# A change to a kernel

A Trainium2 kernel in raw Bass. Each change is traced through the code before it is run; then its result is given, and at the end why.

## The inputs

From the reference program:

~~~python
kernel_name = 'mk_early_fusion_embed_d1_tok_img768_r4_a48635'
~~~

The reference program's inputs, by name, type and shape:

~~~text
x: float32 [64, 3, 64, 64]
x_txt: int32 [64, 32]
fside_BS_position: float32 [64, 32]
fside_BS_age: float32 [64, 32]
itok_BS_0_3: int32 [64, 32]
L0_tok_gamma: float32 [768]
L0_tok_beta: float32 [768]
L0_tok_W_proj: float32 [192, 768]
L0_tok_b_proj: float32 [192]
L0_txt_token_emb: float32 [8000, 192]
L0_txt_seg_emb: float32 [4, 192]
L0_txt_w_age: float32 [1, 191]
L0_txt_b_age: float32 [1, 191]
L0_txt_w0_age: float32 [1, 1]
L0_txt_b0_age: float32 [1, 1]
L0_txt_w_abs: float32 [1, 191]
L0_txt_b_abs: float32 [1, 191]
L0_txt_w0_abs: float32 [1, 1]
L0_txt_b0_abs: float32 [1, 1]
L0_txt_alpha_age: float32 []
L0_txt_alpha_abs: float32 []
L0_txt_alpha_seg: float32 []
L0_attn_bm_in_w: float32 [384, 192]
L0_attn_bm_in_b: float32 [384]
L0_attn_bm_out_w: float32 [192, 192]
L0_attn_bm_out_b: float32 [192]
L0_attn_m_in_w: float32 [768, 192]
L0_attn_m_conv_w: float32 [384, 4]
L0_attn_m_conv_b: float32 [384]
L0_attn_m_xproj_w: float32 [44, 384]
L0_attn_m_dt_w: float32 [384, 12]
L0_attn_m_dt_b: float32 [384]
L0_attn_m_A_log: float32 [384, 16]
L0_attn_m_D: float32 [384]
L0_attn_m_out_w: float32 [192, 384]
L0_attn_ln_g: float32 [192]
L0_attn_ln_b: float32 [192]
L0_ffn_router_w: float32 [8, 192]
L0_ffn_Wg: float32 [8, 768, 192]
L0_ffn_Wu: float32 [8, 768, 192]
L0_ffn_Wd: float32 [8, 192, 768]
~~~

## The kernel

This version passes the check below. Parts that the changes do not touch are left out, as marked.

~~~python
from contextlib import ExitStack
import math
import concourse.bass as bass
from concourse import mybir
F32 = mybir.dt.float32
BF16 = mybir.dt.bfloat16
I32 = mybir.dt.int32
F16 = mybir.dt.float16
ALU = mybir.AluOpType
ACT = mybir.ActivationFunctionType
AX = mybir.AxisListType
B, L, LI, LT = 64, 48, 16, 32
D, DI, NS, R = 192, 384, 16, 12
KH = D // 2
PD = 768
CB = 8
NCH = B // CB
T = CB * L
NT = T // 128
NC = DI // 128
NG = 4
GN = NS // NG
UD = NG * NC
U2 = 2 * UD
NRING = 4
HALF = GN // 2
AHEAD = 2
KC = 3
EPS = 1e-5
E, HF = 8, 768
NTOK = B * L
NTT = NTOK // 128
NJ = 2 * NTT + E - 1
# ... lines 34 to 41 left out
class Steps:
    def __init__(self, sem, names):
        self.sem, self.names = sem, names.split()
    def after(self, name, turn):
        return len(self.names) * turn + self.names.index(name) + 1
def wait(eng, sem, value):
    if isinstance(value, int) and value <= 0:
        return
    eng.wait_ge(sem, value)
def build_mamba(nc, a, dram, ident, logits, sem):
    with ExitStack() as ctx:
        def sb(name, shape, dt=F32):
            return ctx.enter_context(nc.sbuf_tensor(name, shape, dt))
        def pb(name, shape, dt=F32):
            return ctx.enter_context(nc.psum_tensor(name, shape, dt))
# ... lines 57 to 61 left out
        w2t = sb("w2t", [128, NC, D])
# ... lines 63 to 73 left out
        alpha = sb("alpha", [128, 3])
        mask = sb("mask", [128, 1])
        am = sb("am", [128, 2])
        outb = dtw[0:1, 0:D]
        ln_g = sb("ln_g", [128, D])
# ... lines 79 to 84 stand in the diff
        ids = sb("ids", [128, 4], I32)
        taus = sb("taus", [128, 4])
        tok_rows = sb("tok_rows", [128, 2, D])
        seg_rows = sb("seg_rows", [128, 2, D])
        theta = sb("theta", [128, 2, 2, D])
        turns = sb("turns", [128, 2, 2, D])
        resid = sb("resid", [128, 2, 2, D])
# ... lines 92 to 94 left out
        pneg = sb("pneg", [128, 1])
# ... lines 96 to 99 left out
        h_new = sb("h_new", [128, NT, D])
        x1_new = sb("x1_new", [128, NT, D])
        xT = sb("xT", [KH + 1, 2, CB, L])
# ... lines 103 to 113 left out
        yg = sb("yg", [128, 2, NC, T])
        hb = sb("hb", [128, NT, D])
        hb_next = sb("hb_next", [128, NT, D])
        x1 = sb("x1", [128, NT, D])
# ... lines 118 to 126 left out
        outw = ring[0:KH, 2, :, :].rearrange("p n t -> p (n t)")[:, 0:2 * DI].rearrange("p (j o) -> p j o", j=2)
        bmoT = ring[0:KH, 3, :, :].rearrange("p n t -> p (n t)")[:, 0:2 * D].rearrange("p (j o) -> p j o", j=2)
# ... lines 129 to 133 left out
        py = pb("py", [128, 512])
# ... lines 135 to 144 left out
        set_act = sem("setup_act")
        patch_in = sem("patches_loaded")
        ids_in = sem("ids_loaded")
        rows_in = sem("rows_gathered")
        bc_out = sem("b_c_rows_stored")
        brep_in = [sem(f"b_spread{i}") for i in range(NG)]
        crep_in = [sem(f"c_spread{i}") for i in range(NG)]
# ... lines 152 to 154 left out
        scan_ok = sem("scan_done")
        hc_ok = sem("hc_ready")
# ... lines 157 to 162 stand in the diff
        x1_ok = sem("x1_kept")
        full = [sem(f"front{i}_filled") for i in range(2)]
        free = [sem(f"front{i}_freed") for i in range(2)]
# ... lines 166 to 168 left out
        img_sb = sem("image_evacuated")
        passes = {e: sem(f"passes_{e}") for e in ("SP", "Pool", "DVE")}
# ... lines 171 to 177 stand in the diff
        ds = Steps(sem("dir_act"), "silu x exp ln w")
        qv = Steps(sem("back_dve"), "stat aggr stat3 aggr3")
        qp = Steps(sem("back_pool"), "norm gain h2 x3")
        qa = Steps(sem("back_act"), "ln rs ln3 rs3")
        FJOBS = [("xT0", 1), ("xT1", 1)]
# ... lines 183 to 189 stand in the diff
        for i, (name, readers) in enumerate(FJOBS):
            b = i % 2
# ... lines 192 to 194 left out
        def job_start(pe, name, c):
            b, _, fr = JOB[name]
            wait(pe, free[b], nfree[b] * c + fr)
            return pf[b]
        def job_wait(eng, name, c):
            b, fu, _ = JOB[name]
            eng.wait_ge(full[b], nfull[b] * c + fu + 1)
            return pf[b]
        def job_read(eng, name, c):
            b, _, fr = JOB[name]
            eng.wait_ge(free[b], nfree[b] * c + fr + dict(FJOBS)[name])
        def jsem(name, which):
            return (full if which == "full" else free)[JOB[name][0]]
        QJ = 5
        def alone(eng):
            eng.sem_inc(passes[eng.engine.name], 1)
        def sp_load(sp, c):
            if not isinstance(c, int) or c > 0:
                wait(sp, fp.sem, fp.after("theta", c - 1))
                alone(sp)
                wait(sp, fv.sem, fv.after("pstat", c - 1))
# ... lines 216 to 218 left out
                wait(sp, rows_in, 64 * c)
                alone(sp)
            sp.dma_start(ids[:], a["ids"][bass.ds(c, 1)].rearrange("a p k -> p (a k)")).then_inc(ids_in, 16)
            sp.dma_start(taus[:], a["taus"][bass.ds(c, 1)].rearrange("a p k -> p (a k)")).then_inc(ids_in, 16)
            sp.dma_start(ptok[:], a["p_tok"][bass.ds(c, 1)].rearrange("a p k -> p (a k)")).then_inc(patch_in, 16)
# ... lines 224 to 230 stand in the diff
                gp.indirect_dma_start(seg_rows[:, t, :], None, a["seg_emb"], bass.IndirectOffsetOnAxis(ap=ids[:, 2 + t:3 + t], axis=0)).then_inc(rows_in, 16)
        def pool_keep(gp, c):
            gp.wait_ge(fv.sem, fv.after("x1", c))
            wait(gp, hb_ok, c)
            gp.tensor_tensor(hb_next[:], h_new[:], ln_b[:].unsqueeze(1).to_broadcast([128, NT, D]), ALU.add).then_inc(hb_next_ok, 1)
        def pool_kept(gp, c):
            gp.wait_ge(hb_next_ok, c + 1)
# ... lines 238 to 240 left out
        def act_keep(act, c):
            act.wait_ge(fv.sem, fv.after("x1", c))
            wait(act, qfree, QJ * (c - 1) + 2)
            act.activation(x1[:], x1_new[:], ACT.Copy).then_inc(x1_ok, 1)
        def pe_img(pe, c):
            pe.wait_ge(patch_in, 32 * c + 32)
            wait(pe, qfree, QJ * (c - 2) + 2)
            for k in range(PD // 128):
                mm = pe.matmul(pq[:, 0:D], pT[:, k, :], gw[:, k, :], start=(k == 0), stop=(k == PD // 128 - 1))
            mm.then_inc(img_ps, 1)
        def dve_patch_stats(v, c):
            v.wait_ge(patch_in, 32 * c + 32)
            wait(v, fv.sem, fv.after("paggr", c - 1))
# ... lines 254 to 256 left out
            v.wait_ge(fv.sem, fv.after("pstat", c))
            wait(v, fa.sem, fa.after("lnp", c - 1))
            alone(v)
            v.bn_aggr(pmv[:], pst[:].rearrange("p a k -> p (a k)")).then_inc(fv.sem, 1)
            v.wait_ge(fv.sem, fv.after("paggr", c))
            v.tensor_scalar(pneg[:], pmv[:, 0:1], -1.0, None, ALU.mult).then_inc(fv.sem, 1)
        def pool_phase(gp, c):
            gp.wait_ge(ids_in, 32 * c + 32)
            wait(gp, fa.sem, fa.after("lin", c - 1))
            alone(gp)
            wait(gp, fv.sem, fv.after("res3", c - 1))
# ... lines 268 to 276 left out
        def whole_turns(eng, c):
# ... lines 278 to 283 left out
            eng.wait_ge(fp.sem, fp.after("turn", c))
            alone(eng)
# ... lines 286 to 292 stand in the diff
            v.wait_ge(fv.sem, fv.after("res2", c))
            v.scalar_tensor_tensor(fl(resid), fl(turns), -C3, fl(resid), ALU.mult, ALU.add).then_inc(fv.sem, 1)
            v.wait_ge(fv.sem, fv.after("res3", c))
            for s in range(2):
                sh = math.pi / 2 if s == 0 else 0.0
                o = v.tensor_scalar(resid[:, s], resid[:, s], PI_IN - sh, -PI_IN - sh, ALU.min, ALU.max)
# ... lines 299 to 301 left out
        def act_sin(act, c):
            act.wait_ge(fv.sem, fv.after("paggr", c))
            wait(act, fv.sem, fv.after("img", c - 1))
            act.activation(prs[:, 0:1], pmv[:, 1:2], ACT.Ln, bias=eps[:]).then_inc(fa.sem, 1)
            act.wait_ge(fa.sem, fa.after("lnp", c))
            act.activation(prs[:, 1:2], prs[:, 0:1], ACT.Exp, scale=-0.5).then_inc(fa.sem, 1)
            act.preload_act_table_set("silu_and_others")
            act.wait_ge(fv.sem, fv.after("clamp", c))
            for s in range(2):
                o = act.activation(resid[:, s, :, 0:D - 1], resid[:, s, :, 0:D - 1], ACT.Sin, bias=halfpi[:] if s == 0 else 0.0)
            o.then_inc(fa.sem, 1)
            act.preload_act_table_set("natural_log_exp_and_others")
            act.activation(resid[:, :, :, D - 1:D], theta[:, :, :, D - 1:D], ACT.Copy).then_inc(fa.sem, 1)
        def dve_embed(v, c):
            v.wait_ge(img_ps, c + 1)
            wait(v, fv.sem, fv.after("img", c - 1))
            v.wait_ge(fv.sem, fv.after("pneg", c))
            v.scalar_tensor_tensor(img_t[:], proj_sum[:], pneg[:], pq[:, 0:D], ALU.mult, ALU.add).then_inc(img_sb, 1)
            v.wait_ge(img_sb, c + 1)
            v.wait_ge(fa.sem, fa.after("rsp", c))
# ... lines 322 to 341 stand in the diff
            v.wait_ge(fv.sem, fv.after("hstat", c))
            wait(v, fa.sem, fa.after("lnh", c - 1))
            wait(v, fv.sem, fv.after("x1", c - 1))
            alone(v)
# ... lines 346 to 351 stand in the diff
            act.wait_ge(fa.sem, fa.after("lnh", c))
            act.activation(hrs[:, 1, :], hrs[:, 0, :], ACT.Exp, scale=-0.5).then_inc(fa.sem, 1)
        def dve_x1(v, c):
            v.wait_ge(fa.sem, fa.after("rsh", c))
            v.wait_ge(fv.sem, fv.after("haggr", c))
            wait(v, x1_ok, c)
            if not isinstance(c, int) or c > 0:
                wait(v, full[JOB["xT1"][0]], nfull[JOB["xT1"][0]] * (c - 1) + JOB["xT1"][1] + 1)
# ... lines 360 to 362 left out
        def pe_xT(pe, c):
            pe.wait_ge(fv.sem, fv.after("x1", c))
            for k in range(2):
                p = job_start(pe, f"xT{k}", c)
                for t in range(NT):
                    mm = pe.transpose(p[0:KH, 128 * t:128 * t + 128], x1_new[:, t, k * KH:(k + 1) * KH], ident[:])
                mm.then_inc(jsem(f"xT{k}", "full"), 1)
        def act_xT(act, c):
            if not isinstance(c, int) or c > 0:
                wait(act, full[JOB[f"xz1_{2 * NC - 1}"][0]], nfull[JOB[f"xz1_{2 * NC - 1}"][0]] * (c - 1) + JOB[f"xz1_{2 * NC - 1}"][1] + 1)
                wait(act, full[JOB[f"xz1_{2 * NC - 2}"][0]], nfull[JOB[f"xz1_{2 * NC - 2}"][0]] * (c - 1) + JOB[f"xz1_{2 * NC - 2}"][1] + 1)
            for k in range(2):
                p = job_wait(act, f"xT{k}", c)
                act.activation(xT[0:KH, k, :, 0:LI], p[0:KH, 0:128].rearrange("p (b l) -> p b l", b=CB), ACT.Copy)
                o = act.activation(xT[0:KH, k, :, LI:L], p[0:KH, 128:T].rearrange("p (b l) -> p b l", b=CB), ACT.Copy)
                o.then_inc(jsem(f"xT{k}", "free"), 1)
# ... lines 379 to 384 stand in the diff
                    rows = KH + k
                    mm = pe.matmul(p[:, 0:T], wxz[0:rows, d, k, 128 * o:128 * o + 128], xT[0:rows, k].rearrange("p b l -> p (b l)"), start=(k == 0), stop=(k == 1))
                mm.then_inc(jsem(f"xz{d}_{o}", "full"), 1)
        def act_xz(act, c, d, tiles):
            e = 2 * c + d
            if tiles[0] >= NC:
                wait(act, gated, NC * (e - 2) + tiles[-1] - NC + 1)
            else:
                wait(act, dv.sem, dv.after("r", e - 1))
            for o in tiles:
                p = job_wait(act, f"xz{d}_{o}", c)
# ... lines 396 to 400 left out
                op.then_inc(jsem(f"xz{d}_{o}", "free"), 1)
        def pe_conv(pe, c, d, tiles):
            for o in tiles:
                job_read(pe, f"xz{d}_{o}", c)
                p = job_start(pe, f"cv{d}_{o}", c)
                for k in range(KC + 1):
                    at = k if d == 0 else 2 * KC - k
                    mm = pe.matmul(p[:, 0:T], tap_diag[:, o, k, :], xc[:, o, :, at:at + L], start=(k == 0), stop=(k == KC))
                mm.then_inc(jsem(f"cv{d}_{o}", "full"), 1)
        def act_conv(act, c, d):
            e = 2 * c + d
            p = job_wait(act, f"cv{d}_0", c)
            wait(act, dv.sem, dv.after("dt", e - 1))
            act.activation(ea[:, 0, :], p[:, 0:T], ACT.Identity, bias=cb[:, 0:1]).then_inc(jsem(f"cv{d}_0", "free"), 1)
# ... lines 415 to 423 left out
                    act.activation(u[:, d, o], p[:, 0:T], ACT.Silu, bias=cb[:, o:o + 1]).then_inc(jsem(f"cv{d}_{o}", "free"), 1)
# ... lines 425 to 430 left out
        def pe_bc(pe, c, d):
# ... lines 432 to 436 left out
            for i in range(NC):
                mm = pe.matmul(p[0:2 * NS + R, 0:T], xpw[:, i, :], u[:, d, i, :], start=(i == 0), stop=(i == NC - 1))
            mm.then_inc(jsem(f"bc{d}", "full"), 1)
# ... lines 440 to 443 left out
            act.activation(proj[:], p[0:2 * NS + R, 0:T], ACT.Copy).then_inc(jsem(f"bc{d}", "free"), 1)
# ... lines 445 to 458 left out
                pe.matmul(p[:, 0:T], dtw[2 * NS:2 * NS + R, 128 * o:128 * o + 128], proj[2 * NS:2 * NS + R, :], start=True, stop=True).then_inc(jsem(f"dt{d}_{o}", "full"), 1)
# ... lines 460 to 466 left out
                act.activation(dtu[:, d, o, :], p[:, 0:T], ACT.Identity, bias=dtb[:, o:o + 1]).then_inc(jsem(f"dt{d}_{o}", "free"), 1)
# ... lines 468 to 507 left out
        def unit(w):
            d, r = divmod(w, UD)
            o, ng = divmod(r, NG)
# ... lines 511 to 513 left out
        def act_decay(act, c, w):
            d, o, ng = unit(w)
# ... lines 516 to 528 left out
        def pool_input(gp, c, w):
            d, o, ng = unit(w)
# ... lines 531 to 537 left out
            gp.wait_ge(brep_in[ng], 16 * (e + 1))
            wait(gp, y_ok, U + 1 - NRING)
            wait(gp, scan_ok, 2 * (U - AHEAD) + 1)
            gp.tensor_tensor(ring[:, w % NRING], dtu[:, d, o, :].unsqueeze(1).to_broadcast([128, GN, T]), brep[:, ng], ALU.mult).then_inc(dbu_ok, 1)
        def dve_input(v):
            v.wait_ge(dv.sem, dv.after("dt", 0))
# ... lines 544 to 560 stand in the diff
            d, o, ng = unit(w)
            e, U = 2 * c + d, U2 * c + w
            if ng == 0:
                wait(pe, y_sb, NC * e + o)
            for i in range(GN):
                if i % HALF == 0:
                    pe.wait_ge(hc_ok, 2 * U + i // HALF + 1)
                mm = pe.matmul(py[:, 0:T], ident[:], ring[:, w % NRING, i, :], start=(ng == 0 and i == 0), stop=False)
            if ng == NG - 1:
                mm = pe.matmul(py[:, 0:T], skip_diag[:, o, :], u[:, d, o, :], start=False, stop=True)
            mm.then_inc(y_ok, 1)
        def act_y(act, c, d, o):
            wait(act, qfull, QJ * (c - 1) + 2)
            act.wait_ge(filled, 32)
            act.wait_ge(y_ok, U2 * c + UD * d + NG * (o + 1))
# ... lines 576 to 579 left out
        def pool_gate(gp, c, d, o):
# ... lines 581 to 587 left out
            op.then_inc(gated, 1)
        def pe_out(pe, c, tiles):
            pe.wait_ge(gated, NC * (2 * c + 2))
            wait(pe, qfree, QJ * c + tiles[0] // 2)
            for t in tiles:
                at = D * (t % 2)
                for i in range(2 * NC):
                    pe.matmul(pq[:, at:at + D], yg[:, i // NC, i % NC, 128 * t:128 * t + 128], w2t[:, i % NC, :], start=(i == 0), stop=False)
                mm = pe.matmul(pq[:, at:at + D], ones[0:1, :], outb[:], start=False, stop=True)
# ... lines 597 to 616 stand in the diff
            v.wait_ge(zs_ok, 2 * c + 2)
            v.wait_ge(y_ok, U2 * NCH)
            for lo, hi in ((0, LI), (LI, L)):
# ... lines 620 to 626 stand in the diff
                v.wait_ge(x1_ok, c + 1)
                wait(v, h2_out, 16 * c)
            v.wait_ge(qfull, QJ * c + tiles[0] // 2 + 1)
            n = len(tiles)
            v.tensor_tensor(h2[:, tiles[0]:tiles[0] + n, :], pf[tiles[0] // 2][:, 0:n * D].rearrange("p (t k) -> p t k", k=D), x1[:, tiles[0]:tiles[0] + n, :], ALU.add).then_inc(qfree, 1)
# ... lines 632 to 645 left out
        def dve_out(v, c, tiles):
# ... lines 647 to 651 left out
            v.tensor_tensor(h2[:, tiles[0]:tiles[0] + n, :], pq[:, 0:n * D].rearrange("p (t k) -> p t k", k=D), x1[:, tiles[0]:tiles[0] + n, :], ALU.add).then_inc(qfree, 1)
# ... lines 653 to 702 left out
        def sp_store(sp, c, what):
# ... lines 704 to 708 left out
            rows, src, done = (dram["out"], h2, h2_out) if what == "h2" else (dram["x3"][:, 0:D], x3, x3_out)
# ... lines 710 to 714 left out
        def pe_x3T(pe, c, k):
# ... lines 716 to 720 left out
            for t in range(NT):
                mm = pe.transpose(pt[0:KH, 128 * t:128 * t + 128], x3[:, t, k * KH:(k + 1) * KH], ident[:])
            mm.then_inc(qfull, 1)
        def act_x3T(act, c, k):
            act.wait_ge(qfull, QJ * c + 3 + k)
            if k == 0:
                act.wait_ge(fv.sem, fv.after("clamp", min(c + 2, NCH - 1) if isinstance(c, int) else c + 2))
            act.activation(x3T[:, k, :], (pf[k] if at_end(c) else pq)[0:KH, 0:T], ACT.Copy).then_inc(qfree, 1)
        def pe_router(pe, c):
            wait(pe, qfree, QJ * c + 4)
            for t in range(NT):
                for k in range(2):
                    mm = pe.matmul(pq[:, E * t:E * t + E], x3T[:, k, 128 * t:128 * t + 128], rw[:, k, :], start=(k == 0), stop=(k == 1))
            mm.then_inc(qfull, 1)
        def dve_router(v, c):
            v.wait_ge(qfull, QJ * c + QJ)
            v.tensor_copy(logits[:, bass.ds(NT * c, NT), :].rearrange("p t e -> p (t e)"), pq[:, 0:NT * E]).then_inc(qfree, 1)
# ... lines 738 to 754 left out
        ]
# ... lines 756 to 761 stand in the diff
            sp.dma_start(ids[:], a["ids"][0:1].rearrange("a p k -> p (a k)")).then_inc(ids_in, 16)
# ... lines 763 to 772 left out
        def pool_setup(gp):
            gp.memset(ones[:], 1.0)
            gp.memset(ident[:], 0.0).then_inc(set_pool, 1)
            gp.memset(spare, 0.0).then_inc(set_pool, 1)
            gp.wait_ge(set_pool, 2)
            gp.affine_select(out=ident[:], in_=ident[:], compare_op=ALU.not_equal, fill=1.0, base=0, pattern=[[-1, 128]], channel_multiplier=1).then_inc(set_pool, 1)
        def dve_setup(v):
# ... lines 780 to 798 left out
            v.tensor_scalar(am[:], alpha[:, 0:2], mask[:], None, ALU.mult)
# ... lines 800 to 805 stand in the diff
                    v.tensor_scalar(tap_diag[:, o, k, :], ident[:], cw[:, o, k:k + 1], None, ALU.mult)
        def dve_negate(v):
            v.wait_ge(set_act, 2)
            v.tensor_scalar(aneg[:], aneg[:], -1.0, None, ALU.mult).then_inc(set_dve, 1)
            v.wait_ge(set_dve, 4)
        def pe_fold_in(pe, some):
            for i in some:
                d, k, h = GROUPS[i]
                if i >= len(banks):
                    pe.wait_ge(set_act, group_out(i - len(banks)))
                for j in range(2):
                    mm = pe.matmul(banks[i % len(banks)][0:KH + k, 0:DI], bm_in[:, d, j, KH * k:KH * (k + 1) + k], inT[:, j, DI * h:DI * h + DI], start=(j == 0), stop=(j == 1))
                mm.then_inc(set_pe, 1)
        def group_out(i):
            return i + 3
        def act_fold_in(act, some):
            for i in some:
                d, k, h = GROUPS[i]
                act.wait_ge(set_pe, i + 2)
                act.activation(wxz[0:KH + k, d, k, DI * h:DI * h + DI], banks[i % len(banks)][0:KH + k, 0:DI], ACT.Copy).then_inc(set_act, 1)
        def pe_setup(pe):
# ... lines 827 to 831 left out
            for k in range(PD // 128):
                pe.matmul(pf[0][:, 0:D], betas[:, k, :], projT[:, k, :], start=(k == 0), stop=False)
# ... lines 834 to 840 stand in the diff
            act.preload_act_table_set("natural_log_exp_and_others")
            act.wait_ge(set_pe, 1)
            act.activation(proj_sum[:], pf[1][:, 0:D], ACT.Copy)
            act.activation(proj_bias[:], pf[0][:, 0:D], ACT.Copy).then_inc(set_act, 1)
# ... lines 845 to 869 stand in the diff
        BACK = {2: ["out01"], 3: ["out01_add"], 4: ["out2"], 5: ["out2_add"], 6: ["rs"], 7: ["h2_norm"], 11: ["h2"],
# ... lines 871 to 876 left out
        def plan(c, first, last, fetch):
            slots = [[] for _ in range(U2)]
            def put(stage, at, chunk, k):
                for w, names in stage.items():
                    if 0 <= at + w < U2:
                        slots[at + w] += [(s, chunk, k) for s in names]
# ... lines 883 to 891 left out
            taken = [[] for _ in range(U2)]
            for step in ("y_out", "gate"):
                for d in range(2):
                    for o in range(NC):
                        w = UD * d + NG * o + (TAKEN if step == "y_out" else GATES[d][o])
                        if w < U2:
# ... lines 898 to 909 stand in the diff
                put(FETCH, 0, c + 2, 0)
            if last:
                slots[UD + 2].append(("silu", c + 1, 0))
            else:
                put(FRONT, 0, c + 1, 0)
                put(DIR, UD, c + 1, 0)
# ... lines 916 to 935 left out
        def early():
            yield "pstat", 0, 0
            yield "phase", 0, 0
            yield "rows", 0, 0
            yield "turns", 0, 0
            yield "reduce", 0, 0
# ... lines 942 to 948 stand in the diff
            direction = list(in_order(DIR, 0, 0))
            yield from [step for step in direction if step[0] not in gates]
            yield "fold_out", 0, 0
            for which, at in SPREAD.items():
                for ng in range(NG):
                    if at + ng < 0:
                        yield "spread", 0, (0, ng, which)
            yield "input", 0, 0
            for w in range(1, AHEAD):
                yield "ahead", 0, w
            yield "decay", 0, 0
            yield from [step for step in direction if step[0] in gates]
            yield from in_order({w: DIR[w] for w in DIR if w < 0}, 0, 1)
# ... lines 962 to 967 stand in the diff
            return isinstance(c, int) and c == 0
        def at_end(c):
            return isinstance(c, int) and c == NCH - 1
# ... lines 971 to 974 left out
        def program(eng, steps):
            run(eng, steps, early())
            set_up(eng)
# ... lines 978 to 984 stand in the diff
            run(eng, steps, epilogue())
        @block.sync
        def _(sp):
# ... lines 988 to 998 left out
            sp.wait_ge(h2_out, 16 * NCH)
            sp.wait_ge(x3_out, 32 * NCH)
            sp.wait_ge(filled, 32)
        @block.gpsimd
        def _(gp):
# ... lines 1004 to 1018 left out
        def _(act):
            act_setup(act)
            program(act, {
                "rest": lambda e, c, k: act_rest(e),
# ... lines 1023 to 1028 stand in the diff
                "x2_out": lambda e, c, d: act_xz(e, c, d, (2,)),
                "z01_out": lambda e, c, d: act_xz(e, c, d, (3, 4)),
# ... lines 1031 to 1045 left out
        def _(v):
            dve_setup(v)
            program(v, {
                "pstat": lambda e, c, k: dve_patch_stats(e, c),
                "turns": lambda e, c, k: whole_turns(e, c) if at_start(c) else None,
# ... lines 1051 to 1056 stand in the diff
                "input": lambda e, c, k: dve_input(e),
                "scan": dve_scan,
                "out01_add": lambda e, c, k: dve_last_out(e, (0, 1)) if at_end(c) else dve_out(e, c, (0, 1)),
                "out2_add": lambda e, c, k: (dve_last_out(e, (2,)) if at_end(c) else dve_out(e, c, (2,)), dve_stat(e, c)),
# ... lines 1061 to 1064 left out
                "x3": lambda e, c, k: norm_x3(e, c) if at_end(c) else None,
                "logits": lambda e, c, k: dve_router(e, c),
            })
        @block.tensor
        def _(pe):
# ... lines 1070 to 1075 stand in the diff
                "x2": lambda e, c, d: pe_xz(e, c, d, (2,)),
                "z01": lambda e, c, d: pe_xz(e, c, d, (3, 4)),
                "z2": lambda e, c, d: pe_xz(e, c, d, (5,)),
                "conv0": lambda e, c, d: pe_conv(e, c, d, (0,)),
                "conv12": lambda e, c, d: pe_conv(e, c, d, (1, 2)),
                "bc": pe_bc,
# ... lines 1082 to 1089 stand in the diff
                "router": lambda e, c, k: pe_router(e, c),
            })
def build_experts(nc, a, dram, ident, logits, sem):
    with ExitStack() as ctx:
        def sb(name, shape, dt=F32):
            return ctx.enter_context(nc.sbuf_tensor(name, shape, dt))
        def pb(name, shape, dt=F32):
            return ctx.enter_context(nc.psum_tensor(name, shape, dt))
        w13 = sb("w13", [128, E, 2 * HF])
        rest = sb("rest", [128, 2, HF])
# ... lines 1100 to 1104 left out
        col = sb("col", [128, 128], F16)
# ... lines 1106 to 1113 left out
        tile_b = sb("tile_b", [128, NJ], F16)
# ... lines 1115 to 1133 left out
        slot = sb("slot", [128, 2, NTT], I32)
        in_tile = sb("in_tile", [128, 2, NTT], I32)
# ... lines 1136 to 1145 stand in the diff
        begun = sb("begun", [128, NJ, E])
        le = sb("le", [128, NJ, E])
        of_tile = sb("of_tile", [128, NJ, E])
        owner_f = sb("owner_f", [1, NJ])
        owner = sb("owner", [1, NJ], I32)
# ... lines 1151 to 1166 left out
        cnt = yps
        w_in = [sem(f"expert{e}_loaded") for e in range(E)]
        mk = sem("masks_made")
# ... lines 1170 to 1175 stand in the diff
        weights_out = sem("token_weights_stored")
        xs_in = [sem(f"slot_tile_loaded{b}") for b in range(2)]
# ... lines 1178 to 1192 left out
        def alone(eng):
            eng.sem_inc(passes[eng.engine.name], 1)
        block = ctx.enter_context(nc.Block())
        KT = HF // 128
# ... lines 1197 to 1225 left out
        def pe_gu(pe, j, b, n, e):
# ... lines 1227 to 1233 left out
            for lo, hi in pieces:
                for i in range(2):
                    rows = slice(64 * i, 64 * i + 64)
                    mm = pe.matmul(gate_up[i][:, lo:hi], xsT[rows, b, 1, :], rest[rows, b, lo:hi], start=False, stop=True)
# ... lines 1238 to 1246 left out
        def pe_hT(pe, j):
            pe.wait_ge(hid_ok, j + 1)
            wait(pe, ht_sb, j)
            for k in range(KT):
                mm = pe.transpose(hps[:, 128 * k:128 * k + 128], hid[:, 128 * k:128 * k + 128], ident[:])
# ... lines 1252 to 1256 left out
        def pe_down(pe, j, b, e):
            pe.wait_ge(ht_sb, j + 1)
            wait(pe, y_sb, j)
            for k in range(KT):
                mm = pe.matmul(yps[:, 0:D], hidT[:, b, 128 * k:128 * k + 128], wd[:, bass.ds(e, 1), k, :].rearrange("p a n -> p (a n)"), start=(k == 0), stop=(k == KT - 1))
# ... lines 1262 to 1288 left out
        def turn(v, op, name):
            op.then_inc(rv.sem, 1)
            v.wait_ge(rv.sem, rv.after(name, 0))
        def dve_route(v):
# ... lines 1293 to 1317 left out
            v.memset(carry_on[:], 1.0).then_inc(mk_v, 1)
            v.wait_ge(mk_v, 2)
            v.memset(carry_on[:, :, 0:1], 0.0)
            v.tensor_scalar(place[:, NJ:NJ + 1], spare_f[:], MIDDLE, None, ALU.add)
            v.tensor_scalar(upper[:], name_f[:], 0.0, None, ALU.is_ge).then_inc(mk_v, 1)
            v.wait_ge(mk_v, 3)
            v.tensor_tensor(name_f[:], name_f[:], upper[:], ALU.add).then_inc(mk_v, 1)
            v.wait_ge(mk_v, 4)
            v.tensor_copy(name_b[:], name_f[:]).then_inc(mk_v, 1)
# ... lines 1327 to 1341 left out
            turn(v, v.tensor_tensor(cand2[:], pick[:], slotmap[:].unsqueeze(1).to_broadcast([128, 2, NTT, E]), ALU.mult), "s")
            turn(v, v.tensor_reduce(slot_f[:], cand2[:], AX.X, ALU.add), "slots")
            turn(v, v.tensor_copy(slot[:], slot_f[:]), "slot")
            turn(v, v.tensor_scalar(in_tile[:], slot[:], 7, None, ALU.arith_shift_right), "in_tile")
            turn(v, v.tensor_scalar(at_row[:], slot[:], 127, None, ALU.bitwise_and), "at_row")
# ... lines 1347 to 1356 stand in the diff
            v.wait_ge(rt_t, 1)
            turn(v, v.tensor_scalar(empty[:], cnt[:, 0:NJ], 0.0, spare_f[:], ALU.is_equal, ALU.mult), "empty")
            turn(v, v.tensor_scalar(token[:], cnt[:, 0:NJ], 0.0, -1.0, ALU.is_gt, ALU.mult), "above")
            turn(v, v.tensor_tensor(token[:], cnt[:, 0:NJ], token[:], ALU.add), "token")
            turn(v, v.scalar_tensor_tensor(place[:, 0:NJ], token[:], MIDDLE, empty[:], ALU.add, ALU.add), "place")
# ... lines 1362 to 1375 left out
        def _(sp):
# ... lines 1377 to 1380 left out
            sp.dma_start(rest[:, 0, :], a["w13_rest"][:, 0, :]).then_inc(rest_in[0], 16)
# ... lines 1382 to 1401 left out
            sp.wait_ge(xs_in[1], 16 * ((NJ + 1) // 2))
        @block.gpsimd
        def _(gp):
# ... lines 1405 to 1425 left out
            def last(j, b, n, r):
                pool_y(gp, j - 1, 1 - b, n - 1 + b, (r - 1) % 4)
                pool_y(gp, j, b, n, r)
            all_tiles(gp, tile, last)
        @block.scalar
# ... lines 1431 to 1436 stand in the diff
                act_xT(act, j + 1, 1 - b)
                act_hT(act, j, b)
            def last(j, b, n, r):
# ... lines 1440 to 1443 left out
        def _(v):
# ... lines 1445 to 1453 left out
            def last(j, b, n, r):
# ... lines 1455 to 1458 left out
        def _(pe):
            pe.wait_ge(mk, 2)
            pe.wait_ge(rv.sem, rv.after("both", 0))
            pe.matmul(cnt[:, 0:NTT * E], tri[:], both[:].rearrange("p t e -> p (t e)"), start=True, stop=True)
            pe.matmul(cnt[:, NTT * E:2 * NTT * E], every[:], both[:].rearrange("p t e -> p (t e)"), start=True, stop=True).then_inc(rt_p, 1)
# ... lines 1464 to 1470 stand in the diff
            ahead = {}
# ... lines 1472 to 1494 left out
def fusion_block(nc, a, out):
    dram = {
        "x3": nc.dram_tensor("x3_scratch", [NTOK + 128, XW], F32, kind="Internal").ap(),
        "bc": nc.dram_tensor("b_c_rows", [2, 2 * NS, T], F32, kind="Internal").ap(),
        "out": out,
    }
    with ExitStack() as ctx:
        def sem(name):
            return ctx.enter_context(nc.semaphore(name))
        ident = ctx.enter_context(nc.sbuf_tensor("ident", [128, 128], F32))
# ... lines 1505 to 1507 left out
def lay_out(f):
    import numpy as np
    def rows(x, p):
# ... lines 1511 to 1516 left out
    row = lambda n: f[n].reshape(1, -1)
# ... lines 1518 to 1556 left out
~~~

## The check

Each version is built for the chip and then run in the instruction-level simulator with its race detector on. The run must end, and the outputs must be finite and agree with the reference within bounds. A version can fail by a data race, a semaphore race, a deadlock, NaN or inf, wrong values, a read of memory that it has not written, or a refusal by the build. The simulator fills memory that was never written with NaN and refuses most reads of bytes that still belong to an earlier tile. The race detector takes semaphore waits and drains, with what follows from them, as order. Queue order serves between TensorE's matmuls and transposes, except in the row-tile case below; on another engine it does not order a compute instruction's write after an earlier compute instruction's read, whatever the distance. It also counts as data races, when nothing orders them, two engines on one PSUM bank and 32-partition quadrant, reads included; two matmuls from different row tiles of one tiling mode into one bank and quadrant; and two Pool instructions in which different Q7 cores both read or both write the same 16 partitions, the cores being counted from each operand's start partition. A wait on an engine's compute instruction covers its earlier compute instructions. Most reads of SBUF or PSUM bytes last written under another tensor's name are refused, padding included.

## Change 1, to the kernel above

~~~diff
--- before.py
+++ after.py
@@ -79,6 +79,7 @@
         ln_b = sb("ln_b", [128, D])
         rw = sb("rw", [KH, 2, E])
         eps = sb("eps", [128, 1])
+        text_diag = sb("text_diag", [128, 3, 128])
         halfpi = sb("halfpi", [128, 1])
         ptok = sb("ptok", [128, PD])
         pT = sb("pT", [128, PD // 128, 128])
@@ -157,6 +158,7 @@
         y_ok = sem("states_summed")
         y_sb = sem("y_evacuated")
         gated = sem("y_gated")
+        last_gated = sem("last_y_gated")
         zs_ok = sem("gate_silu_done")
         hb_next_ok = sem("h_taken")
         hb_ok = sem("h_kept")
@@ -171,7 +173,8 @@
         h2_out = sem("h2_stored")
         filled = sem("slots_filled")
         x3_out = sem("x3_stored")
-        fv = Steps(sem("front_dve"), "pstat paggr pneg res1 res2 res3 clamp img txt1 txt2 txt3 hstat haggr x1")
+        fv = Steps(sem("front_dve"), "pstat paggr pneg res1 res2 res3 clamp img hstat haggr x1")
+        first_text = sem("first_text_summed")
         fp = Steps(sem("front_pool"), "scaled theta turn round")
         fa = Steps(sem("front_act"), "lnp rsp sin lin lnh rsh")
         dv = Steps(sem("dir_dve"), "m r dt")
@@ -183,7 +186,7 @@
         for d in range(2):
             x, z = ([(f"xz{d}_{NC * i + o}", 1) for o in range(NC)] for i in range(2))
             conv = [(f"cv{d}_{o}", 1) for o in range(NC)]
-            rest = [(f"bc{d}", 1)] + [(f"dt{d}_{o}", 1) for o in range(NC)]
+            rest = [(f"bc{d}", 1)] + [(f"dt{d}_{o}", 1) for o in range(NC)] + [("txt", 1)] * d
             FJOBS += x + conv + rest + z
         JOB = {}
         nfull, nfree = [0, 0], [0, 0]
@@ -224,7 +227,10 @@
             sp.dma_start(pT[:].rearrange("p k t -> p (k t)"), a["p_T"][bass.ds(c, 1)].rearrange("a p k -> p (a k)")).then_inc(patch_in, 16)
         def pool_rows(gp, c):
             gp.wait_ge(ids_in, 32 * c + 32)
-            wait(gp, fv.sem, fv.after("txt3", c - 1))
+            if c == 1:
+                gp.wait_ge(first_text, 3)
+            if c > 1:
+                job_wait(gp, "txt", c - 2)
             alone(gp)
             for t in range(2):
                 gp.indirect_dma_start(tok_rows[:, t, :], None, a["tok_emb"], bass.IndirectOffsetOnAxis(ap=ids[:, t:t + 1], axis=0)).then_inc(rows_in, 16)
@@ -286,7 +292,10 @@
             eng.tensor_scalar(turns[:], turns[:], MAGIC, -MAGIC, ALU.add, ALU.add).then_inc(fp.sem, 1)
         def dve_reduce(v, c):
             v.wait_ge(fp.sem, fp.after("round", c))
-            wait(v, fv.sem, fv.after("txt2", c - 1))
+            if c == 1:
+                v.wait_ge(first_text, 3)
+            if c > 1:
+                job_wait(v, "txt", c - 2)
             v.scalar_tensor_tensor(fl(resid), fl(turns), -C1, fl(theta), ALU.mult, ALU.add).then_inc(fv.sem, 1)
             v.wait_ge(fv.sem, fv.after("res1", c))
             v.scalar_tensor_tensor(fl(resid), fl(turns), -C2, fl(resid), ALU.mult, ALU.add).then_inc(fv.sem, 1)
@@ -322,20 +331,27 @@
             wait(v, fv.sem, fv.after("x1", c - 1))
             wait(v, hb_next_ok, c)
             v.scalar_tensor_tensor(h_new[:, 0, :], img_t[:], prs[:, 1:2], proj_bias[:], ALU.mult, ALU.add).then_inc(fv.sem, 1)
+        def dve_first_text(v):
+            c = 0
             v.wait_ge(fa.sem, fa.after("lin", c))
             v.wait_ge(rows_in, 64 * c + 64)
             for t in range(2):
                 o = v.scalar_tensor_tensor(h_new[:, 1 + t, :], resid[:, 0, t, :], am[:, 0:1], tok_rows[:, t, :], ALU.mult, ALU.add)
-            o.then_inc(fv.sem, 1)
-            v.wait_ge(fv.sem, fv.after("txt1", c))
+            o.then_inc(first_text, 1)
+            v.wait_ge(first_text, 1)
             for t in range(2):
                 o = v.scalar_tensor_tensor(h_new[:, 1 + t, :], resid[:, 1, t, :], am[:, 1:2], h_new[:, 1 + t, :], ALU.mult, ALU.add)
-            o.then_inc(fv.sem, 1)
-            v.wait_ge(fv.sem, fv.after("txt2", c))
+            o.then_inc(first_text, 1)
+            v.wait_ge(first_text, 2)
             for t in range(2):
                 o = v.scalar_tensor_tensor(h_new[:, 1 + t, :], seg_rows[:, t, :], alpha[:, 2:3], h_new[:, 1 + t, :], ALU.mult, ALU.add)
-            o.then_inc(fv.sem, 1)
-            v.wait_ge(fv.sem, fv.after("txt3", c))
+            o.then_inc(first_text, 1)
+        def dve_stats(v, c):
+            v.wait_ge(fv.sem, fv.after("img", c))
+            if c == 0:
+                v.wait_ge(first_text, 3)
+            else:
+                job_read(v, "txt", c - 1)
             for t in range(NT):
                 o = v.bn_stats(hst[:, t, :], h_new[:, t, :])
             o.then_inc(fv.sem, 1)
@@ -346,6 +362,27 @@
             for t in range(NT):
                 o = v.bn_aggr(hmv[:, t, :], hst[:, t, :])
             o.then_inc(fv.sem, 1)
+        def pe_text(pe, c):
+            if c == NCH:
+                job_start(pe, "txt", c - 1)
+                pe.sem_inc(jsem("txt", "full"), 1)
+                return
+            p = job_start(pe, "txt", c - 1)
+            pe.wait_ge(rows_in, 64 * c + 64)
+            pe.wait_ge(fa.sem, fa.after("lin", c))
+            parts = ((ident[:], tok_rows[:]), (text_diag[:, 0, :], resid[:, 0]), (text_diag[:, 1, :], resid[:, 1]), (text_diag[:, 2, :], seg_rows[:]))
+            for i, (weight, rows) in enumerate(parts):
+                mm = pe.matmul(p[:, 0:2 * D], weight, rows.rearrange("p t k -> p (t k)"), start=(i == 0), stop=(i == 3))
+            mm.then_inc(jsem("txt", "full"), 1)
+        def act_text(act, c):
+            if c == NCH:
+                job_wait(act, "txt", c - 1)
+                act.sem_inc(jsem("txt", "free"), 1)
+                return
+            p = job_wait(act, "txt", c - 1)
+            act.wait_ge(fv.sem, fv.after("x1", c - 1))
+            act.wait_ge(hb_next_ok, c)
+            act.activation(h_new[:, 1:NT, :].rearrange("p t k -> p (t k)"), p[:, 0:2 * D], ACT.Copy).then_inc(jsem("txt", "free"), 1)
         def act_embed_rs(act, c):
             act.wait_ge(fv.sem, fv.after("haggr", c))
             act.activation(hrs[:, 0, :], hmv[:, :, 1], ACT.Ln, bias=eps[:]).then_inc(fa.sem, 1)
@@ -379,6 +416,8 @@
         def pe_xz(pe, c, d, tiles):
             if tiles[0] == 0:
                 job_read(pe, "xT1", c)
+                if at_start(c) and d == 1:
+                    pe.wait_ge(set_act, len(GROUPS) + 3)
             for o in tiles:
                 p = job_start(pe, f"xz{d}_{o}", c)
                 for k in range(2):
@@ -544,17 +583,19 @@
             v.tensor_tensor(dtu[:, 0, 0, :], dt_[:, 0, 0, :], u[:, 0, 0, :], ALU.mult).then_inc(dtu_ok, 1)
             v.wait_ge(dtu_ok, 1)
             v.wait_ge(brep_in[0], 16)
+            v.wait_ge(set_act, len(GROUPS) + 3)
             v.tensor_tensor(ring[:, 0], dtu[:, 0, 0, :].unsqueeze(1).to_broadcast([128, GN, T]), brep[:, 0], ALU.mult).then_inc(dbu_ok, 1)
         def dve_scan(v, c, w):
             d, o, ng = unit(w)
             e, U = 2 * c + d, U2 * c + w
             v.wait_ge(dbu_ok, U + 1)
-            v.wait_ge(crep_in[ng], 16 * (e + 1))
             for i in range(2):
                 h, x = states[i][:, 0:HALF * T], half_of(ring[:, w % NRING], i)
                 h_in, x_in = (h, x) if d == 0 else (h[:, ::-1], x[:, ::-1])
                 v.wait_ge(da_ok, 2 * U + i + 1)
                 v.tensor_tensor_scan(h_in, h_in, x_in, 0.0, ALU.mult, ALU.add).then_inc(scan_ok, 1)
+                if i == 0:
+                    v.wait_ge(crep_in[ng], 16 * (e + 1))
                 v.wait_ge(scan_ok, 2 * U + i + 1)
                 v.tensor_tensor(x, h, half_of(crep[:, ng], i), ALU.mult).then_inc(hc_ok, 1)
         def pe_sum(pe, c, w):
@@ -597,20 +638,22 @@
             mm.then_inc(qfull, 1)
         def last_out(t):
             return pf[t // 2][:, D * (t % 2):D * (t % 2) + D]
-        def pe_last_out(pe, early):
+        def pe_last_out(pe, blocks):
             c = NCH - 1
-            blocks = range(2 * NC - 1) if early else (2 * NC - 1,)
-            pe.wait_ge(gated, NC * (2 * c + 2) - (1 if early else 0))
-            if early:
+            if blocks[-1] < 2 * NC - 1:
+                pe.wait_ge(gated, NC * (2 * c) + blocks[-1] + 1)
+            else:
+                pe.wait_ge(last_gated, 1)
+            if blocks[0] == 0:
                 for b in range(2):
                     pe.wait_ge(free[b], nfree[b] * NCH)
-            if early:
                 pe.matmul(pf[0][:, 0:2 * D], ones[0:1, :], outb[:].unsqueeze(1).to_broadcast([1, 2, D]), start=True, stop=False)
                 pe.matmul(pf[1][:, 0:D], ones[0:1, :], outb[:], start=True, stop=False)
             for t in range(NT):
                 for i in blocks:
-                    mm = pe.matmul(last_out(t), yg[:, i // NC, i % NC, 128 * t:128 * t + 128], w2t[:, i % NC, :], start=False, stop=not early and t > 0)
-                if not early and t > 0:
+                    at_last = i == 2 * NC - 1 and t > 0
+                    mm = pe.matmul(last_out(t), yg[:, i // NC, i % NC, 128 * t:128 * t + 128], w2t[:, i % NC, :], start=False, stop=at_last)
+                if at_last:
                     mm.then_inc(qfull, 1)
         def dve_last_gate(v):
             c, d, o = NCH - 1, 1, NC - 1
@@ -620,7 +663,7 @@
                 yv = py[:, 0:T].rearrange("p (b l) -> p b l", b=CB)[:, :, lo:hi]
                 zv = zs[:, d, o, :].rearrange("p (b l) -> p b l", b=CB)[:, :, lo:hi]
                 op = v.tensor_tensor(yg[:, d, o, CB * lo:CB * hi].rearrange("p (b l) -> p b l", b=CB), yv, zv, ALU.mult)
-            op.then_inc(gated, 1)
+            op.then_inc(last_gated, 1)
         def dve_last_out(v, tiles):
             c = NCH - 1
             if tiles[0] == 0:
@@ -756,6 +799,8 @@
         LOADED = 16 * len(loads)
         banks = [py] + [s[:, 512 * i:512 * i + 512] for s in states for i in range(2)]
         GROUPS = [(d, k, h) for d in range(2) for h in range(2) for k in range(2)]
+        SOON = range(len(GROUPS) // 2)
+        LATE = range(len(GROUPS) // 2, len(GROUPS))
         def sp_setup(sp):
             for dst, src in tau_loads:
                 sp.dma_start(dst, src).then_inc(tau_in, 16)
@@ -800,6 +845,8 @@
         def dve_diagonals(v):
             v.wait_ge(w_in, LOADED)
             v.wait_ge(set_pool, 3)
+            for k in range(3):
+                v.tensor_scalar(text_diag[:, k, :], ident[:], am[:, k:k + 1] if k < 2 else alpha[:, 2:3], None, ALU.mult)
             for o in range(NC):
                 v.tensor_scalar(skip_diag[:, o, :], ident[:], dskip[:, o:o + 1], None, ALU.mult)
                 for k in range(KC + 1):
@@ -834,7 +881,7 @@
             pe.matmul(pf[0][:, 0:D], ones[0:1, :], projb, start=False, stop=True).then_inc(set_pe, 1)
             pe_img(pe, 0)
             pe.wait_ge(fold_in, 16 * len(fold_loads))
-            pe_fold_in(pe, range(len(GROUPS)))
+            pe_fold_in(pe, SOON)
             pe.wait_ge(set_act, 1)
         def act_setup(act):
             act_loads(act)
@@ -845,25 +892,30 @@
         def act_rest(act):
             act.wait_ge(w_in, LOADED)
             act.activation(aneg[:], aneg[:], ACT.Exp).then_inc(set_act, 1)
-            act_fold_in(act, range(len(GROUPS)))
+            act_fold_in(act, SOON)
         def pe_fold_out(pe):
+            pe_fold_in(pe, LATE)
             for i in range(NC):
+                n = len(GROUPS) + i
+                pe.wait_ge(set_act, group_out(n - len(banks)))
                 for j in range(2):
-                    mm = pe.matmul(banks[i][:, 0:D], outw[:, j, 128 * i:128 * i + 128], bmoT[:, j, :], start=(j == 0), stop=(j == 1))
+                    mm = pe.matmul(banks[n % len(banks)][:, 0:D], outw[:, j, 128 * i:128 * i + 128], bmoT[:, j, :], start=(j == 0), stop=(j == 1))
             mm.then_inc(set_pe, 1)
         def act_w2t(act):
+            act_fold_in(act, LATE)
             act.wait_ge(set_pe, len(GROUPS) + 2)
             for i in range(NC):
-                op = act.activation(w2t[:, i, :], banks[i][:, 0:D], ACT.Copy)
+                op = act.activation(w2t[:, i, :], banks[(len(GROUPS) + i) % len(banks)][:, 0:D], ACT.Copy)
             op.then_inc(set_act, 1)
             act.wait_ge(set_act, len(GROUPS) + 3)
         def set_up(eng):
             eng.wait_ge(set_dve, 4)
-            eng.wait_ge(set_act, len(GROUPS) + 2)
+            eng.wait_ge(set_act, group_out(SOON[-1]))
             eng.wait_ge(set_pool, 3)
             eng.wait_ge(w_in, LOADED)
         FETCH = {10: ["load"], 14: ["pstat"], 19: ["phase"], 23: ["turns"]}
-        FRONT = {2: ["reduce"], 3: ["rows"], 6: ["sin"], 7: ["img", "embed", "embed_rs"], 9: ["x1"], 10: ["xT", "xT_out"]}
+        FRONT = {2: ["reduce"], 3: ["rows"], 6: ["sin", "img"], 7: ["embed"], 8: ["stats", "embed_rs"], 10: ["xT", "xT_out"]}
+        TEXT = {7: ["txt", "txt_out"]}
         DIR = {-1: ["x01", "x01_out"], 0: ["x2", "conv0", "x2_out"], 1: ["conv0_out", "conv12"], 2: ["silu"],
                4: ["bc", "bc_out"], 5: ["bc_store", "dt01", "dt01_out"], 6: ["dt2"], 7: ["dt2_out"], 8: ["z01", "softplus", "plus"],
                9: ["steps", "z01_out", "z2"], 10: ["z2_out"]}
@@ -898,12 +950,16 @@
                             taken[w].append((step, c, (d, o)))
                         elif not first:
                             taken[w - U2].append((step, c - 1, (d, o)))
+            if not last:
+                put({9: ["x1"]}, 0, c + 1, 0)
             put(DIR, 0, c, 1)
+            put(TEXT, 0, c + 1, 0)
             if not first:
                 put(BACK, 0, c - 1, 0)
             put(KEEP, 0, c, 0)
             if last:
-                slots[U2 - 1].append(("last_early", c, 0))
+                slots[U2 - 2].append(("last_out", c, range(NC)))
+                slots[U2 - 1].append(("last_out", c, range(NC, NC + 1)))
             if first:
                 put({0: FETCH[10] + FETCH[14] + FETCH[19] + FETCH[23]}, 0, 1, 0)
             if fetch:
@@ -942,7 +998,7 @@
             yield "diagonals", 0, 0
             yield "sin", 0, 0
             yield "rest", 0, 0
-            for step in ("embed", "embed_rs", "x1", "negate", "xT", "xT_out"):
+            for step in ("embed", "first_text", "stats", "embed_rs", "x1", "negate", "xT", "xT_out"):
                 yield step, 0, 0
         def prologue():
             gates = ("z01", "z01_out", "z2", "z2_out")
@@ -962,6 +1018,7 @@
         def epilogue():
             c = NCH - 1
             yield "sum", c, U2 - 1
+            yield "last_out", c, range(NC + 1, NC + 2)
             yield "last_gate", c, 0
             yield from in_order(BACK, c, 0)
         def at_start(c):
@@ -978,7 +1035,7 @@
             run(eng, steps, prologue())
             run(eng, steps, plan(0, True, False, True))
             run(eng, steps, plan(1, False, False, True))
-            with eng.Fori(2, NCH - 2) as c:
+            for c in range(2, NCH - 2):
                 run(eng, steps, plan(c, False, False, True))
             run(eng, steps, plan(NCH - 2, False, False, False))
             run(eng, steps, plan(NCH - 1, False, True, False))
@@ -1023,6 +1080,7 @@
                 "fold_out": lambda e, c, k: act_w2t(e),
                 "sin": lambda e, c, k: act_sin(e, c),
                 "embed_rs": lambda e, c, k: act_embed_rs(e, c),
+                "txt_out": lambda e, c, k: act_text(e, c),
                 "xT_out": lambda e, c, k: act_xT(e, c),
                 "keep_x1": lambda e, c, k: act_keep(e, c),
                 "x01_out": lambda e, c, d: act_xz(e, c, d, (0, 1)),
@@ -1051,6 +1109,8 @@
                 "reduce": lambda e, c, k: dve_reduce(e, c),
                 "diagonals": lambda e, c, k: dve_diagonals(e),
                 "negate": lambda e, c, k: dve_negate(e),
+                "first_text": lambda e, c, k: dve_first_text(e),
+                "stats": lambda e, c, k: dve_stats(e, c),
                 "embed": lambda e, c, k: (e.wait_ge(set_act, 1) if at_start(c) else None, dve_embed(e, c)),
                 "x1": lambda e, c, k: dve_x1(e, c),
                 "steps": dve_steps,
@@ -1070,6 +1130,7 @@
             pe_setup(pe)
             program(pe, {
                 "img": lambda e, c, k: pe_img(e, c),
+                "txt": lambda e, c, k: pe_text(e, c),
                 "fold_out": lambda e, c, k: pe_fold_out(e),
                 "xT": lambda e, c, k: pe_xT(e, c),
                 "x01": lambda e, c, d: pe_xz(e, c, d, (0, 1)),
@@ -1082,8 +1143,8 @@
                 "dt01": lambda e, c, d: pe_dt(e, c, d, (0, 1)),
                 "dt2": lambda e, c, d: pe_dt(e, c, d, (2,)),
                 "sum": pe_sum,
-                "last_early": lambda e, c, k: pe_last_out(e, True),
-                "out01": lambda e, c, k: pe_last_out(e, False) if at_end(c) else pe_out(e, c, (0, 1)),
+                "last_out": lambda e, c, k: pe_last_out(e, k),
+                "out01": lambda e, c, k: pe_last_out(e, range(2 * NC - 1, 2 * NC)) if at_end(c) else pe_out(e, c, (0, 1)),
                 "out2": lambda e, c, k: None if at_end(c) else pe_out(e, c, (2,)),
                 "x3T0": lambda e, c, k: pe_x3T(e, c, 0),
                 "x3T1": lambda e, c, k: pe_x3T(e, c, 1),
@@ -1136,10 +1197,12 @@
         at_row = sb("at_row", [128, 2, NTT], I32)
         in_tile_f = sb("in_tile_f", [128, 2, NTT], F16)
         at_row_f = sb("at_row_f", [128, 2, NTT], F16)
-        is_tile = sb("is_tile", [128, NTT, NJ], F16)
+        is_tile = sb("is_tile", [128, NJ, NTT], F16)
+        tile_each = sb("tile_each", [128, NJ, NTT], F16)
+        col_each = sb("col_each", [128, 128, NTT], F16)
         name_b = sb("name_b", [128, NTT], F16)
-        id_tile = sb("id_tile", [128, 2, NTT, NJ], F16)
-        is_row = sb("is_row", [128, 2, NTT, 128], F16)
+        id_tile = sb("id_tile", [128, 2, NJ, NTT], F16)
+        is_row = sb("is_row", [128, 2, 128, NTT], F16)
         empty = sb("empty", [128, NJ])
         token = sb("token", [128, NJ])
         place = sb("place", [128, NJ + 1], I32)
@@ -1170,6 +1233,7 @@
         mk_g = sem("ones_made")
         own_g = sem("token_weights_by_expert")
         mk_v = sem("masks_made_dve")
+        each_ok = sem("masks_by_token_made")
         rt_a = sem("routing_exp")
         rt_p = sem("routing_counts")
         rt_t = sem("tokens_by_slot")
@@ -1347,10 +1411,11 @@
             turn(v, v.tensor_copy(in_tile_f[:], in_tile[:]), "in_tile_f")
             turn(v, v.tensor_copy(at_row_f[:], at_row[:]), "at_row_f")
             v.wait_ge(mk_v, 5)
+            v.wait_ge(each_ok, 1)
             for k in range(2):
-                turn(v, v.tensor_tensor(is_tile[:], tile_b[:].unsqueeze(1).to_broadcast([128, NTT, NJ]), in_tile_f[:, k].unsqueeze(2).to_broadcast([128, NTT, NJ]), ALU.is_equal), f"tile{k}")
-                turn(v, v.tensor_tensor(id_tile[:, k], is_tile[:], name_b[:].unsqueeze(2).to_broadcast([128, NTT, NJ]), ALU.mult), f"id{k}")
-                turn(v, v.tensor_tensor(is_row[:, k], col[:].unsqueeze(1).to_broadcast([128, NTT, 128]), at_row_f[:, k].unsqueeze(2).to_broadcast([128, NTT, 128]), ALU.is_equal), f"row{k}")
+                turn(v, v.tensor_tensor(is_tile[:], tile_each[:], in_tile_f[:, k].unsqueeze(1).to_broadcast([128, NJ, NTT]), ALU.is_equal), f"tile{k}")
+                turn(v, v.tensor_tensor(id_tile[:, k], is_tile[:], name_b[:].unsqueeze(1).to_broadcast([128, NJ, NTT]), ALU.mult), f"id{k}")
+                turn(v, v.tensor_tensor(is_row[:, k], col_each[:], at_row_f[:, k].unsqueeze(1).to_broadcast([128, 128, NTT]), ALU.is_equal), f"row{k}")
             turn(v, v.tensor_tensor(le[:], tile_f[:].unsqueeze(2).to_broadcast([128, NJ, E]), ends[:].unsqueeze(1).to_broadcast([128, NJ, E]), ALU.is_ge), "ge")
             turn(v, v.tensor_reduce(owner_f[:], le[0:1], AX.X, ALU.add), "sum")
             turn(v, v.tensor_scalar(owner[:], owner_f[:], float(E - 1), None, ALU.min), "owner")
@@ -1431,6 +1496,9 @@
         def _(act):
             act.wait_ge(rv.sem, rv.after("diff", 0))
             act.activation(wt[1][:], wt[1][:], ACT.Exp).then_inc(rt_a, 1)
+            act.wait_ge(mk_v, 2)
+            act.activation(tile_each[:], tile_b[:].unsqueeze(2).to_broadcast([128, NJ, NTT]), ACT.Copy)
+            act.activation(col_each[:], col[:].unsqueeze(2).to_broadcast([128, 128, NTT]), ACT.Copy).then_inc(each_ok, 1)
             act_xT(act, 0, 0)
             def tile(j, b, n, r):
                 act_gate(act, j)
@@ -1464,7 +1532,7 @@
             for k in range(2):
                 pe.wait_ge(rv.sem, rv.after(f"row{k}", 0))
                 for t in range(NTT):
-                    mm = pe.matmul(cnt[:, 0:NJ], is_row[:, k, t, :], id_tile[:, k, t, :], start=(k == 0 and t == 0), stop=(k == 1 and t == NTT - 1))
+                    mm = pe.matmul(cnt[:, 0:NJ], is_row[:, k, :, t], id_tile[:, k, :, t], start=(k == 0 and t == 0), stop=(k == 1 and t == NTT - 1))
             mm.then_inc(rt_t, 1)
             pe.wait_ge(rv.sem, rv.after("owner", 0))
             pe_xT(pe, 0, 0, 1)
~~~

### Trace

**Step 1, the diff in order.**
- `text_diag` [128,3,128] F32 is new, at 1536 B per partition.
- `last_gated` and `first_text` are new semaphores. `fv` loses txt1 to txt3, leaving 11 names.
- `FJOBS` gains `txt` after dt1_2: 29 jobs on two `pf` banks instead of 28.
- `pool_rows` and `dve_reduce` wait on `first_text` or on the txt job.
- `dve_embed` splits into embed, `dve_first_text` and `dve_stats`. `pe_text` and `act_text` are new.
- `pe_xz` and `dve_input` gain `set_act` waits. The `crep_in` wait moves after the first scan.
- `pe_last_out` takes block ranges. `dve_last_gate` increments `last_gated`.
- The fold is split into SOON and LATE.
- `FRONT` changes slots, `TEXT` is added, and `Fori` becomes a Python loop.
- In the experts, masks become token-innermost; ACT makes `tile_each` and `col_each`, signalled by `each_ok`.

**Step 2, job numbering.** xT0 and xT1 are 0 and 1, and d=0 takes 2..14. For d=1, x is 15..17, cv 18..20, bc 21, dt 22..24, txt 25, z 26..28. Bank 0 now has 15 jobs and bank 1 has 14. `b, fu, _ = JOB[name]` with per-bank `nfull[b]`/`nfree[b]` handles unequal counts. Does PE issue in that order? dt2 is slot 6, txt slot 7, z01 slot 8, z2 slot 9 and the next xT slot 10, so it does. z1_5 (28) and the next xT0 share bank 0. xT0 waits for z2_out, and ACT runs z2_out (from `put(DIR, 0, c, 1)`) before xT_out in slot 10. No cycle appears.

**Step 3, the text matmul.** `pe_text(c)` uses job txt of turn c-1. For c=1 it waits `rows_in` 128, `fa` lin of turn 1, and `free[1]` through dt1_1. Operands are [128,128] weights and a 384-column fp32 moving operand, which fits one 2 KiB bank. Four matmuls run with start on the first only. The sum is tok + am0·resid0 + am1·resid1 + alpha2·seg, as before.

Who writes `text_diag` before PE reads it? `dve_diagonals` does; `negate` follows on DVE and increments `set_dve`, and PE's `set_up` waits `set_dve` 4. Is `am` itself finished, having no increment? In `early`, pstat and reduce precede diagonals, and DVE waits there on its own later increments, such as `v.wait_ge(fv.sem, fv.after("pstat", c))`. That wait covers `am`.

**Step 4, overwriting the text inputs.** `dve_reduce(c)` overwrites `resid`. For c=2 it waits `full[1]` for txt turn 0, which is the matmul of chunk 1; for c=1 it waits `first_text` 3. At c=7 it waits turn 5, the text of chunk 6. `pool_rows` has the same waits before gathering. The ACT writes to `resid` follow clamp, and clamp follows that wait.

**Step 5, `h_new`.** `act_text` writes blocks 1..2 after `fv` x1 of c-1 and `hb_next_ok` c, which cover DVE's and Pool's readers. `dve_stats(c)` waits `job_read(v, "txt", c - 1)` and img. For c=0 it waits `first_text` 3. DVE's block 0 and ACT's blocks are disjoint bytes.

Can ACT stall at slot 7 for ever? DVE's embed in that slot already waited for the same `hb_next_ok`. The y_out steps of earlier slots stand before txt_out, so a Pool gate that needs one is served first. The slot of `KEEP` is left out, so this rests partly on the old wait.

**Step 6, `fv` order.** DVE issues reduce (2), embed (7), stats (8), x1 (9), then pstat of the next fetch at 14. That matches the 11 names turn by turn. ACT's embed_rs at 8 waits haggr from DVE slot 8, behind txt_out at ACT slot 7, so progress is acyclic.

**Step 7, the dummy txt.** At c == NCH, PE runs `job_start` and then `sem_inc` on `full[1]`. The earlier `full[1]` increments were consumed by the readers whose frees PE has just awaited. ACT waits on that before its `free[1]` increment, and z1_4 waits for the free. Nothing can meet a wait out of turn.

**Step 8, fold.** There are five banks. SOON 0..3 use banks 0..3. LATE 4..7 use 4,0,1,2, and w2t n=8..10 use 3,4,0. The waits are `group_out(0)`=3 for i=5, then 4 and 5; for n=8..10 they are 6, 7 and 8. Each is the copy that frees its bank. `set_pe` reaches 1+8+1=10 and act_w2t waits `len(GROUPS)+2`=10. The last `set_act` is 11.

PE reads `wxz` for d=1 only after `set_act` 11. ACT decays write `states` after `act_w2t`, and `pe_sum` follows scans.

**Step 9, ring aliases.** `outw` and `bmoT` lie in ring slots 2 and 3. Pool's w=2 waits `scan_ok` 1, which needs an ACT decay after w2t. Slot 0 has the new DVE wait. Does Pool's w=1 hit a late fold operand? Where `inT` and `bm_in` live is left out, as are `pool_input`'s first waits. DVE and Pool both increment `dbu_ok`, and `dve_scan` waits value 1, so a version free of semaphore races needs w=1 ordered behind DVE's increment, which now follows `set_act` 11. That is an inference, not a printed line.

**Step 10, ending.** `last_out` (0..2) waits `gated` 6·7+3=45; (3) waits 46, (4) waits 47, (5) waits `last_gated` 1. The old code already waited 47 at slot 23, so the earlier gates are reachable. `free[b]` ≥ `nfree[b]`·8 includes the dummy. Start matmuls cover 384 columns of `pf[0]` and 192 of `pf[1]`, and later ones use start=False. Only block 5 increments `qfull`, for t=1 and t=2.

**Step 11, scan and loop.** `crep_in` is awaited before the first multiply that reads `crep`. Every `c` is now an integer, so `c == 1` works. pe_img at slot 6 waits qfree of out2_add, which is at slot 5.

**Step 12, experts.** `NTT`=24 and `NJ`=55. `tile_each[p,j,t]`=`tile_b[p,j]` and `col_each[p,r,t]`=`col[p,r]`, exact in F16. The broadcasts are transposed consistently, and PE reads `[:, k, :, t]` with a 24-element step, inside the column-step range the Trainium skill gives for fast weight load. DVE waits `each_ok`. ACT reads after `mk_v` 2; the writers of `tile_b` and `col` are left out. The growth is about 9 KB; the total cannot be formed.

**Step 13, forecast.** No printed line yields a fault. The riskiest new access is the late fold reading setup operands beside the prologue, closed on DVE by `v.wait_ge(set_act, len(GROUPS) + 3)`. What remains is a possible race through unseen aliases. A pass is expected.

Verdict before the run: it passes the check (chance of passing: 75 in 100).

### Result

The version passed the check.

## Why change 1 passed

A near version failed with a semaphore race:

~~~text
SemaphoreRace: PE (I-11189) increments semaphore 133:front1_filled from 110 to 111 and is not ordered after Activation (I-5783)'s wait for it >= 110, which can be met by PE (I-11173) (incremented it to 110) and also by this update: on hardware the wait may pass after either.
~~~

From that version to this one:

~~~diff
--- before.py
+++ after.py
@@ -159,4 +159,5 @@
         y_sb = sem("y_evacuated")
         gated = sem("y_gated")
+        last_gated = sem("last_y_gated")
         zs_ok = sem("gate_silu_done")
         hb_next_ok = sem("h_taken")
@@ -364,4 +365,5 @@
         def pe_text(pe, c):
             if c == NCH:
+                job_start(pe, "txt", c - 1)
                 pe.sem_inc(jsem("txt", "full"), 1)
                 return
@@ -639,5 +641,8 @@
         def pe_last_out(pe, blocks):
             c = NCH - 1
-            pe.wait_ge(gated, NC * (2 * c) + blocks[-1] + 1)
+            if blocks[-1] < 2 * NC - 1:
+                pe.wait_ge(gated, NC * (2 * c) + blocks[-1] + 1)
+            else:
+                pe.wait_ge(last_gated, 1)
             if blocks[0] == 0:
                 for b in range(2):
@@ -659,5 +664,5 @@
                 zv = zs[:, d, o, :].rearrange("p (b l) -> p b l", b=CB)[:, :, lo:hi]
                 op = v.tensor_tensor(yg[:, d, o, CB * lo:CB * hi].rearrange("p (b l) -> p b l", b=CB), yv, zv, ALU.mult)
-            op.then_inc(gated, 1)
+            op.then_inc(last_gated, 1)
         def dve_last_out(v, tiles):
             c = NCH - 1
~~~

The weakest place is the filler `txt` job of the last turn, where PE has no matmul and only increments a semaphore. `txt` is job 25, on bank 1 with twelve jobs before it, and bank 1 has 14 jobs a turn. In turn 7 dt1_1 (job 23) therefore fills `full[1]` to 14·7 + 12 = 110, and the filler raises it to 111.

In the near version `pe_text` at `c == NCH` ran the bare `pe.sem_inc(jsem("txt", "full"), 1)`. The message names exactly that: 110 to 111, not ordered after Activation's wait for >= 110, which either increment could meet.

The added `job_start(pe, "txt", c - 1)` waits for `free[1]` >= 14·7 + 12 = 110. That count needs Activation's release of dt1_1, which follows its wait, so the increment can no longer meet it. The deciding rule is the message's: an increment that could meet a wait must be ordered after it, or after the increments that the wait counted.

`last_gated` likely prevents a second such race (not run). PE's wait for `gated` >= 47 now stands after the last `pe_sum`, so `y_ok` alone would not order DVE's final gate increment after it; whether that increment would be ordered after the ones the wait counts rests on left-out lines. In the earlier passing kernel that wait preceded the last sum.

On a chip. No chip run of this version is shown, and a pass in the simulator leaves that open.

The trace in hindsight. The forecast was right. Step 7 decided it: it takes the filler's `job_start`, sees that the frees PE has awaited prove the earlier `full[1]` increments consumed, and so closes the near version's race, though without the values 110 and 111.

Step 10 counted the `gated` waits 45, 46 and 47 but did not ask why DVE's last gate needed its own semaphore.

Step 9 rested on left-out lines for `inT`, `bm_in` and `pool_input`'s first waits. Step 5 leaned on unseen plan lines, and step 12 on unseen writers of `tile_b` and `col` and on an unformed space total. The pass settles these doubts for the checker only.

To carry over. When a rotating-buffer job gets a placeholder that only increments the "full" semaphore, check that the increment still waits for the previous reader's release, as a real job does; otherwise, unless it is ordered after the increments which that reader's wait counts, it can satisfy that pending wait.
